# A change to a kernel

A Trainium2 kernel in raw Bass for eight cores. Each change is traced through the code before it is run; then its result is given, and at the end why.

## The inputs

From the reference program:

~~~python
kernel_name = 'mk_conv_seq_d4_conv_nchw512_r2_236206'
~~~

The reference program's inputs, by name, type and shape, before any split over the cores:

~~~text
x: float32 [8, 256, 32, 32]
L0_conv_gn_w: float32 [256]
L0_conv_gn_b: float32 [256]
L0_conv_wq: float32 [256, 256]
L0_conv_bq: float32 [256]
L0_conv_wk: float32 [256, 256]
L0_conv_bk: float32 [256]
L0_conv_wv: float32 [256, 256]
L0_conv_bv: float32 [256]
L0_conv_wp: float32 [256, 256]
L0_conv_bp: float32 [256]
L1_conv_gn_gamma: float32 [256]
L1_conv_gn_beta: float32 [256]
L1_conv_wq: float32 [256, 256]
L1_conv_bq: float32 [256]
L1_conv_wk: float32 [256, 256]
L1_conv_bk: float32 [256]
L1_conv_wv: float32 [256, 256]
L1_conv_bv: float32 [256]
L1_conv_wp: float32 [256, 256]
L1_conv_bp: float32 [256]
L2_conv_Wq: float32 [32, 256]
L2_conv_bq: float32 [32]
L2_conv_Wk: float32 [32, 256]
L2_conv_bk: float32 [32]
L2_conv_Wv: float32 [256, 256]
L2_conv_bv: float32 [256]
L2_conv_gamma: float32 [1]
L3_conv_w_proj: float32 [256, 768]
L3_conv_b_proj: float32 [768]
L3_conv_w_out: float32 [256, 256]
L3_conv_b_out: float32 [256]
~~~

## The kernel

This version passes the check below. Parts that the changes do not touch are left out, as marked.

~~~python
from contextlib import ExitStack
import concourse.bass as bass
from concourse import mybir
F32 = mybir.dt.float32
F32R = mybir.dt.float32r
ALU = mybir.AluOpType
ACT = mybir.ActivationFunctionType
AX_X = mybir.AxisListType.X
CORES = 8
P = 128
C = 256
CT = C // P
N = 1024
NT = N // P
CH = 512
NCH = N // CH
TCH = CH // P
GROUPS = 32
GN_EPS = 1e-6
D = 32
H = 8
HG = P // D
NG = H // HG
ST = 3 * D
SCALE_C = float(C) ** -0.5
SCALE_D = float(D) ** -0.5
DMA = 16
VW = C + 2
BLK = NG * NCH
# ... lines 30 to 33 left out
SINGLES = NCH * PAIRS
# ... lines 35 to 37 left out
PV_BANK, DEN_BANK, MAX_BANK = 3, 4, 5
# ... lines 39 to 48 left out
SMALL = {}
for _l in range(2):
    for _name in ("gn_w", "gn_b", "bq", "bk", "bv", "bp"):
        SMALL[_l, _name] = (len(SMALL) * CT, CT)
_at = len(SMALL) * CT
for _key, _width in (((2, "bv"), CT), ((2, "gamma"), 1), ((2, "bq"), 1), ((2, "bk"), 1), ((3, "b"), 3 * NG), ((3, "b_out"), CT)):
# ... lines 55 to 57 left out
def build(nc, x, consts, small_dram, w_gn, w2, w3, out):
    ctx = ExitStack()
    with ctx:
        def sb(name, shape, dt=F32):
            return ctx.enter_context(nc.sbuf_tensor(name, shape, dt))
        def sem(name):
            return ctx.enter_context(nc.semaphore(name))
        def sems(name, n):
            return [sem(f"{name}{i}") for i in range(n)]
        banks = ctx.enter_context(nc.psum_tensor("banks", [P, 8, CH], F32))
        xa = sb("xa", [P, CT, N])
# ... lines 69 to 72 left out
        PB = 3
        probs = sb("probs", [P, PB, N])
        turned = sb("turned", [P, NCH, 2, NT, CH], F32R)
        q2, k2 = u_hi[0:ST, 0, :], u_hi[0:ST, 1, :]
        raw = sb("raw", [P, 2, 4, CT, C])
        u_w = [sb(f"u_w_{s}", [P, CT, C], F32R) for s in ("hi", "lo")]
        v_w = [sb(f"v_w_{s}", [P, CT, VW], F32R) for s in ("hi", "lo")]
# ... lines 80 to 88 left out
        out_w = sb("out_w", [P, CT, C])
        small = sb("small", [P, NS])
        ident_mean = sb("ident_mean", [P, 2, P])
        ident, gmean = ident_mean[:, 0, :], ident_mean[:, 1, :]
        ones = sb("ones", [P, D])
        bq_wide = sb("bq_wide", [P, 2, CT, P])
        u_b = sb("u_b", [P, 2, CT])
        o_b = sb("o_b", [P, 3, CT])
        t_b = sb("t_b", [P, 2])
        out_b = sb("out_b", [P, CT])
        def col(l, name):
            at, width = SMALL[l, name]
            return small[:, at:at + width]
        stats = sb("stats", [P, CT, NCH, 6])
        mv = sb("mv", [P, CT, 2])
        gm, dm, vv, ve = (sb(n, [P, CT]) for n in ("gm", "dm", "vv", "ve"))
# ... lines 105 to 107 left out
        rstd, gn_s, gn_t = (sb(n, [P, CT]) for n in ("rstd", "gn_s", "gn_t"))
        t_row, row_max, full_max, bias, den, rden = (sb(n, [P, NT]) for n in ("t_row", "row_max", "full_max", "bias", "den", "rden"))
        stacks = [[turned[:, g, 1 - part].rearrange("p (c h) n -> p c h n", c=NCH) for part in range(2)] for g in range(NG)]
        split_at = [a[:, t, :] for a in (u_hi, u_lo) for t in range(CT)]
        split_at += [v.rearrange("p (a j) c -> p a (j c)", a=2)[:, a, :] for v in (v_hi, v_lo) for a in range(2)]
        qk3 = [[(split_at[4 * g + 2 * part], split_at[4 * g + 2 * part + 1]) for part in range(2)] for g in range(NG)]
        v3 = raw[:, 0].rearrange("p a t c -> p (a t c)").rearrange("p (j c) -> p j c", j=NT)
        heads = raw[:, 1].rearrange("p a t c -> p (a t c)").rearrange("p (g n) -> p g n", g=NG)
        probs3 = [h.rearrange("p t n -> p (t n)"), probs[:, 0:2, :].rearrange("p b n -> p (b n)"), raw23[:, 0:HG * CH],
                  sb("probs3a", [P, HG * CH]), sb("probs3b", [P, HG * CH])]
        probs3 = [b.rearrange("p (h n) -> p h n", h=HG) for b in probs3]
        heads_raw = probs[:, 2, 0:CH]
        rden3 = sb("rden3", [P, CH])
        rden_turned = sb("rden_turned", [P, CH // D])
# ... lines 122 to 133 stand in the diff
        stats_made = sem("stats_made")
        mv_made, gmean_made, gvar_in, gvar_made, ve_made, rstd_made, norm_made = (
            sems(n, 2) for n in ("mv_made", "gmean_made", "gvar_in", "gvar_made", "ve_made", "rstd_made", "norm_made"))
        h_made = sems("h_made", 2)
        hi_done, lo_done = sems("hi_done", 4), sems("lo_done", 4)
        u_made, u_hi_done, u_lo_done = sems("u_made", 3), sems("u_hi_done", 3), sems("u_lo_done", 3)
        v_made, v_hi_done, v_lo_done, t_made = sems("v_made", 3), sems("v_hi_done", 3), sems("v_lo_done", 3), sems("t_made", 2)
        s_made, bias_set, exp_done, rden_done, p_done = (sems(n, 3) for n in ("s_made", "bias_set", "exp_done", "rden_done", "p_done"))
        turn_made, turned_hi, turned_lo = sems("turn_made", 3), sems("turned_hi", 3), sems("turned_lo", 3)
        acc_made, x_new = sems("acc_made", 3), sems("x_new", 3)
        unit_made, unit_hi, unit_full, unit_lo = sem("unit_made"), sem("unit_hi"), sem("unit_full"), sem("unit_lo")
        stacked, pool_stacked, ones_placed = sems("stacked", len(STACKS)), sem("pool_stacked"), sem("ones_placed")
        first_made, first_done = sem("first_made"), sem("first_done")
        max3_made, max3_done, head_max_made, rows_made, rows_done = (sem(n) for n in ("max3_made", "max3_done", "head_max_made", "rows_made", "rows_done"))
        rows_placed = sems("rows_placed", BLK)
        ring3_full, ring3_free, pv3_made, pv3_copied = sem("ring3_full"), sem("ring3_free"), sem("pv3_made"), sem("pv3_copied")
        sum3_done, sum3_used, den3_made = sem("sum3_done"), sem("sum3_used"), sem("den3_made")
        inverted, heads_div, proj_made, out_done, stored = (sem(n) for n in ("inverted", "heads_div", "proj_made", "out_done", "stored"))
        def tile(t):
            return slice(t * P, (t + 1) * P)
        def chunk(ch):
            return slice(ch * CH, (ch + 1) * CH)
        def pair(first):
            return banks[:, first:first + 2, :].rearrange("p a n -> p (a n)")
        def value_banks(j2):
            return 4 + 2 * (j2 % 2)
        def turned_half(part, it, half):
            return turned[:, it // TCH, part, half * TCH:(half + 1) * TCH, tile(it % TCH)]
        def turn_bank(half):
            return banks[:, 4 + half, :].rearrange("p (j n) -> p j n", n=P)
# ... lines 164 to 169 stand in the diff
        BESIDE = 2
        LATE = 1
        FIRST_BANK = 2
        START3 = [("unit", 2), ("unit", 3), ("unit", 4), ("unit", 5), ("first", 0), ("unit", 6), ("first", 1), ("unit", 7), ("first", 2),
                  ("unit", 8), ("first", 3), ("unit", 9), ("unit", 10)]
        def unit_bank(n):
            return banks[:, UNIT_BANKS[n % len(UNIT_BANKS)], :]
        def qk_before(n):
# ... lines 178 to 180 left out
        def stack_of(kind, g, ch):
            n = [k == kind and of == g and ch in chunks for k, of, chunks in STACKS].index(True)
            return stacked[n], 3 * DMA * (HG - POOL_HEADS if n == POOL_STACK else HG)
# ... lines 184 to 214 left out
        def stack(eng, n, of_group, done):
            kind, g, chunks = STACKS[n]
            part = "qk".index(kind)
            lo_row, at = (2, 1)[part], slice(chunks[0] * CH, (chunks[-1] + 1) * CH)
            eng.wait_ge(unit_lo, qk_before(unit_index(kind, g, chunks[-1]) + 1))
            for hd in of_group:
                for r in range(3):
                    src = qk3[g][part][r == lo_row][D * hd:D * (hd + 1), at]
                    dst = stacks[g][part][D * r:D * (r + 1), chunks[0]:chunks[-1] + 1, hd, :]
                    src = src.rearrange("p (c n) -> p c n", n=CH)
                    eng.dma_start(dst.bitcast(F32), src.bitcast(F32)).then_inc(done, DMA)
# ... lines 226 to 235 stand in the diff
            sp.dma_start(raw2, w2).then_inc(w2_loaded, DMA)
            sp.dma_start(raw3, w3[:, 0:3]).then_inc(w3_loaded, DMA)
            sp.dma_start(out_w[:, :, :], w3[:, 3]).then_inc(out_w_loaded, DMA)
            def place_rows(n):
                sp.wait_ge(*rows_copied(n))
                dst = stacks[n // NCH][0][ST:ST + 1, n % NCH, :, :].rearrange("p h (t q) -> p (h t) q", q=P)
                sp.dma_start(dst.bitcast(F32), max_rows[n % 2].bitcast(F32)).then_inc(rows_placed[n], DMA)
            for n in range(POOL_STACK):
                stack(sp, n, range(HG), stacked[n])
            stack(sp, POOL_STACK, range(POOL_HEADS, HG), stacked[POOL_STACK])
            place_rows(0)
            for n in range(POOL_STACK + 1, len(STACKS)):
                stack(sp, n, range(HG), stacked[n])
            for n in range(1, BLK):
                place_rows(n)
            for ch in range(NCH):
                for t in range(CT):
                    sp.wait_ge(out_done, CT * ch + t + 1)
                    sp.dma_start(out[:, t, chunk(ch)], xa[:, t, chunk(ch)]).then_inc(stored, DMA)
            sp.wait_ge(stored, DMA * NCH * CT)
        @block.tensor
        def _(pe):
            mm = nc.tensor.matmul
            def mm3(dst, lhs, rhs, first, last):
                for n, (i, j) in enumerate(((0, 0), (0, 1), (1, 0))):
                    ins = mm(dst, lhs[i], rhs[j], start=first and n == 0, stop=last and n == 2)
                return ins
            def halves(both, *at):
                return [b[at] for b in both]
            full = slice(0, P)
            h_both, u_both, v_both = (h_hi, h_lo), (u_hi, u_lo), (v_hi, v_lo)
            def make_u_weights(l):
                pe.wait_ge(wqk_loaded[l], DMA)
                if l:
                    pe.wait_ge(exp_done[l - 1], NT)
                for t in range(CT):
                    for m in range(CT):
                        ins = mm(banks[:, 0, t * C:(t + 1) * C], raw[:, l, 0, m, tile(t)], raw[:, l, 1, m, :], start=m == 0, stop=m == CT - 1)
                ins.then_inc(uw_made[l], 1)
# ... lines 275 to 310 stand in the diff
                    if l < 2:
                        pe.wait_ge(uw_lo_done[l], 1)
# ... lines 313 to 320 stand in the diff
                        for i in range(2):
                            mm(banks[:, k, :], u_w[i][:, t, tile(which)], h_hi[:, t, chunk(ch)], start=t == 0 and i == 0, stop=False)
                    for t in range(CT):
                        pe.wait_ge(lo_done[l], CT * ch + t + 1)
                        ins = mm(banks[:, k, :], u_w[0][:, t, tile(which)], h_lo[:, t, chunk(ch)], start=False, stop=t == CT - 1)
                else:
                    for t in range(CT):
                        pe.wait_ge(lo_done[l], CT * ch + t + 1)
                        ins = mm3(banks[0:ST, k, :], halves(qk_w2, full, which, t), halves(h_both, full, t, chunk(ch)), t == 0, t == CT - 1)
                ins.then_inc(u_made[l], 1)
            def convolve_values(l, j2):
                if j2 == 0 and l == 2:
                    pe.wait_ge(w2_lo, 2)
                if j2 == 0 and l < 2:
# ... lines 335 to 340 stand in the diff
                for e in range(2):
                    for t in range(CT):
                        ins = mm3(banks[:, value_banks(j2) + e, 0:width], halves(h_both, full, t, tile(2 * j2 + e)), halves(w, full, t),
                                  t == 0, t == CT - 1)
                ins.then_inc(v_made[l], 1)
            def scores(l, it):
                if it < 2:
                    pe.wait_ge(u_lo_done[l], 4)
                else:
                    pe.wait_ge(exp_done[l], it - 1)
                for half in range(NCH):
                    dst = banks[:, 2 * (it % 2) + half, :]
                    if l == 2:
                        ins = mm(dst, q2[:, tile(it)], k2[:, chunk(half)], start=True, stop=True)
                    else:
                        for t in range(CT):
                            ins = mm3(dst, halves(u_both, full, t, tile(it)), halves(h_both, full, t, chunk(half)), t == 0, t == CT - 1)
                ins.then_inc(s_made[l], 1)
            def turn(l, it):
                pe.wait_ge(p_done[l], it + 1)
                for half in range(NCH):
# ... lines 362 to 365 left out
                    for j in range(TCH):
                        ins = nc.tensor.transpose(turn_bank(half)[:, j, :], probs[:, it % PB, tile(half * TCH + j)], ident)
                    ins.then_inc(turn_made[l], 1)
            def weigh(l, ch, mt, keys):
                if keys[0] == 0:
                    if mt == 0:
                        pe.wait_ge(turned_lo[l], halves_turned(TCH * (ch + 1) - 1, NCH - 1))
                    if ch == 0:
                        pe.wait_ge(v_lo_done[l], NT // 2)
                    else:
                        pe.wait_ge(x_new[l], mt + 1)
                for jt in keys:
                    ins = mm3(banks[:, 6 + mt, :], halves(v_both, full, jt, tile(mt)), [turned[:, ch, part, jt, :] for part in range(2)],
                              jt == 0, jt == NT - 1)
                if keys[-1] == NT - 1:
                    ins.then_inc(acc_made[l], 1)
            def attend(l):
                all_keys, early, late = range(NT), range(NT // 2), range(NT // 2, NT)
                if l < 2:
                    for k in range(4):
                        convolve_u(l, k)
                        if l == 0 and k < CT:
                            make_v_weights(0, k)
                    convolve_values(l, 0)
                    convolve_values(l, 1)
                else:
                    convolve_u(l, 0)
                    convolve_u(l, 1)
                    convolve_values(l, 0)
                    convolve_values(l, 1)
                    convolve_u(l, 2)
                    convolve_u(l, 3)
                scores(l, 0)
# ... lines 399 to 406 left out
                    weigh(l, 0, 0, all_keys)
                    turn(l, NT - 2)
                else:
                    weigh(l, 0, 0, early)
                    turn(l, NT - 3)
                    weigh(l, 0, 0, late)
                    turn(l, NT - 2)
# ... lines 414 to 434 stand in the diff
            attend(2)
            def convolve3(n):
                kind, g, at = UNITS[n]
                dst = unit_bank(n)
                pe.wait_ge(lo_done[3], CT * ((at if kind != "v" else at // 2) + 1))
                if n == 0:
                    pe.wait_ge(w3_lo, 3)
                if BESIDE <= n < 2 * BESIDE:
                    pe.wait_ge(x_new[2], CT + 1 + n - BESIDE)
# ... lines 444 to 448 left out
                if kind == "v":
                    for e in range(2):
                        for t in range(CT):
                            ins = mm3(dst[:, e * C:(e + 1) * C], halves(h_both, full, t, tile(2 * at + e)), halves(w_qkv3, full, 2, t), t == 0, t == CT - 1)
                else:
                    for t in range(CT):
                        ins = mm3(dst, halves(w_qkv3, full, "qk".index(kind), t, tile(g)), halves(h_both, full, t, chunk(at)), t == 0, t == CT - 1)
                ins.then_inc(unit_made, 1)
            def first_maxima(half, t):
                pe.wait_ge(unit_hi, 1 + unit_index("k", 0, half))
                if half or t:
                    pe.wait_ge(first_done, NCH * (half * TCH + t))
                for hd in range(HG):
                    rows = slice(D * hd, D * (hd + 1))
                    ins = mm(banks[:, FIRST_BANK + hd, :], qk3[0][0][0][rows, tile(t)], qk3[0][1][0][rows, chunk(half)], start=True, stop=True)
                    if hd % 2:
                        ins.then_inc(first_made, 1)
            def row_max3(c):
                n, m = 1 + c // SINGLES, c % SINGLES
                hd, t, half = m // (NCH * TCH), m // NCH % TCH, m % NCH
                g, ch = n // NCH, n % NCH
                if m == 0:
                    pe.wait_ge(*stack_of("q", g, ch))
                    pe.wait_ge(pool_stacked, 3 * POOL_HEADS * DMA)
                    for key_chunk in range(NCH):
                        pe.wait_ge(*stack_of("k", g, key_chunk))
                if c == 0:
                    pe.wait_ge(first_done, 2 * NCH * TCH)
# ... lines 477 to 480 left out
                mm(max_bank(c), stacks[g][0][0:ST, ch, hd, tile(t)], stacks[g][1][0:ST, half, hd, :], start=True, stop=True).then_inc(max3_made, 1)
            def turn_max3(n):
# ... lines 483 to 485 left out
                mm(row_bank(n), head_max[:, n, :], ident, start=True, stop=True).then_inc(rows_turned(n)[0], 1)
            def score3(s, hd):
                n = s // NT
                g, ch, jt = n // NCH, n % NCH, s % NT
                if jt == 0 and hd == 0:
                    if n == 0:
                        pe.wait_ge(unit_full, qk_before(len(UNITS)))
                        pe.wait_ge(unit_hi, len(UNITS))
                        pe.wait_ge(first_done, 2 * NCH * TCH)
                        pe.wait_ge(*stack_of("q", 0, 0))
                        for key_chunk in range(NCH):
                            pe.wait_ge(*stack_of("k", 0, key_chunk))
                    pe.wait_ge(ones_placed, g + 1)
                    pe.wait_ge(rows_placed[n], DMA)
                use, dst = ring("score", s, hd)
# ... lines 501 to 505 left out
                mm(dst, stacks[g][1][0:ST + 1, jt // TCH, hd, tile(jt % TCH)], stacks[g][0][0:ST + 1, ch, hd, :], start=True, stop=True).then_inc(ring3_full, 1)
            def weigh3(s):
# ... lines 508 to 513 left out
                for hd in range(HG):
                    ins = mm(banks[D * hd:D * (hd + 1), PV_BANK, :], v3[:, jt, (n // NCH * HG + hd) * D:(n // NCH * HG + hd + 1) * D],
                             probs3[s % PB3][:, hd, :], start=jt == 0, stop=jt == NT - 1)
                ins.then_inc(pv3_made, 1)
            def add_denominators(s, first, last):
                for hd in range(HG):
                    ins = mm(banks[D * hd:D * (hd + 1), DEN_BANK, :], ones[:, :], probs3[s % PB3][:, hd, :], start=first, stop=last)
                return ins
            def denominators(k):
                n, at = k // (NT // 2), k % (NT // 2)
                pe.wait_ge(sum3_done, k + 1)
                if at == 0 and n:
                    pe.wait_ge(inverted, (DIVIDE_PARTS - 1) * (n - 1) + 1)
                ins = add_denominators(2 * k, at == 0, at == NT // 2 - 1)
                ins.then_inc(sum3_used, 1)
            def project(ch, t, groups):
                pe.wait_ge(heads_div, groups[-1] * NCH + ch + 1)
# ... lines 531 to 534 left out
                for group in groups:
                    ins = mm(proj_bank(t), out_w[:, group, tile(t)], heads[:, group, chunk(ch)], start=group == 0, stop=group == NG - 1)
                if groups[-1] == NG - 1:
                    ins.then_inc(proj_made, 1)
# ... lines 539 to 559 left out
            for s in range(STEPS3):
# ... lines 561 to 574 left out
                if n == BLK - 1 and jt == PROJ_AT:
                    for t in range(CT):
                        project(0, t, range(NG))
            for t in range(CT):
                project(1, t, range(1))
            denominators(STEPS3 // 2 - 2)
            add_denominators(STEPS3 - 2, False, False)
            pe.wait_ge(ring3_free, ring("score", STEPS3 - 1, HG - 1)[0] + 1)
            add_denominators(STEPS3 - 1, False, True).then_inc(den3_made, 1)
            weigh3(STEPS3 - 1)
            for t in range(CT):
                project(1, t, range(1, NG))
# ... lines 587 to 592 stand in the diff
                act.wait_ge(uw_made[l], 1)
                run(u_w[0].rearrange("p t c -> p (t c)"), banks[:, 0, :], ACT.Copy).then_inc(uw_hi_done[l], 1)
            def split_v_weights(l):
                act.wait_ge(vw_made[l], CT)
                run(v_w[0][:, :, :], banks[:, VW_BANK:VW_BANK + CT, 0:VW], ACT.Copy).then_inc(vw_hi_done[l], 1)
            def normalise(l, ch):
                act.wait_ge(norm_made[l], 1)
                for t in range(CT):
                    run(h_hi[:, t, chunk(ch)], xa[:, t, chunk(ch)], ACT.Identity, bias=gn_t[:, t:t + 1], scale=gn_s[:, t:t + 1]).then_inc(hi_done[l], 1)
            def split_input(l, ch, tiles=range(CT)):
                for t in tiles:
                    act.wait_ge(x_new[l - 1], CT * ch + t + 1)
                    run(h_hi[:, t, chunk(ch)], xa[:, t, chunk(ch)], ACT.Copy).then_inc(hi_done[l], 1)
            def split_u(l, k):
                which, ch = k % 2, k // 2
# ... lines 608 to 614 stand in the diff
            def split_values(l, j2):
                act.wait_ge(v_made[l], j2 + 1)
                first = value_banks(j2)
                run(v_hi[:, 2 * j2:2 * j2 + 2, :], banks[:, first:first + 2, 0:C], ACT.Copy).then_inc(v_hi_done[l], 1)
            def exps(l, it):
                act.wait_ge(bias_set[l], it + 1)
                if it >= PB:
                    act.wait_ge(turn_made[l], halves_turned(it - PB, NCH - 1))
                run(probs[:, it % PB, :], pair(2 * (it % 2)), ACT.Exp, bias=bias[:, it:it + 1], scale=SCALE_C if l < 2 else 1.0,
                    accum_out=den[:, it:it + 1]).then_inc(exp_done[l], 1)
            def split_turned(l, it):
                for half in range(NCH):
                    act.wait_ge(turn_made[l], halves_turned(it, half))
                    run(turned_half(0, it, half), turn_bank(half), ACT.Copy).then_inc(turned_hi[l], 1)
            def attend(l):
# ... lines 630 to 649 left out
                for it in range(2, NT):
                    if it > 2:
                        if it >= LAG[l]:
                            split_turned(l, it - LAG[l])
                        exps(l, it)
                    else:
                        exps(l, it)
                        if it >= LAG[l]:
# ... lines 658 to 672 stand in the diff
            split_input(2, 0)
            act.wait_ge(w3_loaded, DMA)
            for part in range(3):
                run(w_qkv3[0][:, part], raw3[:, part], ACT.Copy).then_inc(w3_hi, 1)
            split_input(2, 1)
            attend(2)
            split_input(3, 0)
            def unit_high(n):
                kind, g, at = UNITS[n]
                act.wait_ge(unit_made, n + 1)
                if kind == "v":
                    run(v3[:, 2 * at:2 * at + 2, :].rearrange("p t c -> p (t c)"), unit_bank(n), ACT.Copy).then_inc(unit_hi, 1)
                else:
                    part = "qk".index(kind)
                    run(qk3[g][part][0][:, chunk(at)], unit_bank(n), ACT.Identity, bias=col(3, "b")[:, part * NG + g:part * NG + g + 1]).then_inc(unit_hi, 1)
            def unit_entire(n):
                kind, g, at = UNITS[n]
# ... lines 690 to 694 left out
                run(unit_whole(k), unit_bank(n), ACT.Identity, bias=col(3, "b")[:, part * NG + g:part * NG + g + 1]).then_inc(unit_full, 1)
            def copy_rows(n):
                act.wait_ge(*rows_turned(n))
                if n >= 2:
                    act.wait_ge(rows_placed[n - 2], DMA)
                run(max_rows[n % 2], row_bank(n), ACT.Copy, scale=-1.0).then_inc(rows_copied(n)[0], 1)
            def exp3(s):
# ... lines 702 to 710 left out
                for hd in range(HG):
                    use, src = ring("score", s, hd)
                    act.wait_ge(ring3_full, use + 1)
                    run(probs3[s % PB3][:, hd, :], src, ACT.Exp, scale=SCALE_D).then_inc(ring3_free, 1)
# ... lines 715 to 739 left out
        def _(pool):
            tt = nc.gpsimd.tensor_tensor
            pool.wait_ge(set_for_pool, 1)
            pool.wait_ge(small_loaded, DMA)
            for l in range(2):
                tt(bq_wide[:, l, :, :], ones[:, 0:1].unsqueeze(2).to_broadcast([P, CT, P]), col(l, "bq").unsqueeze(2).to_broadcast([P, CT, P]),
                   ALU.mult).then_inc(bq_wide_set, 1)
            def attend(l):
                for it in range(NT):
                    pool.wait_ge(exp_done[l], it + 1)
                    tt(rden[:, it:it + 1], den[:, it:it + 1], neg_one[:, :], ALU.pow).then_inc(rden_done[l], 1)
                    pool.wait_ge(rden_done[l], it + 1)
                    tt(probs[:, it % PB, :], probs[:, it % PB, :], rden[:, it:it + 1].to_broadcast([P, N]), ALU.mult).then_inc(p_done[l], 1)
            for l in range(3):
                if l < 2:
                    pool.wait_ge(ve_made[l], 1)
                    tt(rstd[:, :], ve[:, :], neg_half[:, :], ALU.pow).then_inc(rstd_made[l], 1)
                if l == 0:
                    pool.wait_ge(w2_loaded, DMA)
                    tt(gamma_wv, raw_v2, col(2, "gamma").to_broadcast([P, CT * C]), ALU.mult).then_inc(gamma_done, 1)
# ... lines 760 to 764 left out
            def unit_low(n):
                kind, g, at = UNITS[n]
# ... lines 767 to 770 left out
                tt(lo[:, chunk(at)], unit_whole(qk_before(n)), hi[:, chunk(at)].bitcast(F32), ALU.subtract).then_inc(unit_lo, 1)
# ... lines 772 to 775 left out
            tt(h_lo[:, 0, chunk(1)], xa[:, 0, chunk(1)], h_hi[:, 0, chunk(1)].bitcast(F32), ALU.subtract).then_inc(lo_done[3], 1)
# ... lines 777 to 781 left out
            for g in range(1, NG):
                place_ones(g)
            def sum_pair(k):
# ... lines 785 to 787 left out
                tt(both, both, other, ALU.add).then_inc(sum3_done, 1)
            def divide_heads(n):
                pool.wait_ge(inverted, (DIVIDE_PARTS - 1) * (n + 1))
                pool.wait_ge(pv3_copied, n + 1)
                tt(heads[:, n // NCH, chunk(n % NCH)], heads_raw, rden3[:, :], ALU.mult).then_inc(heads_div, 1)
# ... lines 793 to 797 left out
        def _(dve):
            tt, ts, stt = nc.vector.tensor_tensor, nc.vector.tensor_scalar, nc.vector.scalar_tensor_tensor
            links = [0]
            def link(ins):
                links[0] += 1
                ins.then_inc(chain, 1)
                dve.wait_ge(chain, links[0])
            nc.vector.memset(neg_half[:, :], -0.5)
            nc.vector.memset(neg_one[:, :], -1.0)
            nc.vector.memset(ones[:, :], 1.0).then_inc(set_for_pool, 1)
            link(nc.vector.memset(neg_scale[:, :], -SCALE_C))
            def statistics(ch, tiles=range(CT)):
                for t in tiles:
                    nc.vector.bn_stats(stats[:, t, ch, :], xa[:, t, chunk(ch)]).then_inc(stats_made, 1)
            def normalise(l):
                dve.wait_ge(stats_made, (l + 1) * CT * NCH)
# ... lines 814 to 833 stand in the diff
                    dve.wait_ge(hi_done[l], part)
                    tt(h_lo[:, t, chunk(ch)], h[:, t, chunk(ch)], h_hi[:, t, chunk(ch)].bitcast(F32), ALU.subtract).then_inc(lo_done[l], 1)
            def split_input(l, ch, tiles=range(CT)):
                for t in tiles:
                    dve.wait_ge(hi_done[l], ch * CT + t + 1)
                    tt(h_lo[:, t, chunk(ch)], xa[:, t, chunk(ch)], h_hi[:, t, chunk(ch)].bitcast(F32), ALU.subtract).then_inc(lo_done[l], 1)
            def split_u_weights(l):
                dve.wait_ge(uw_hi_done[l], 1)
# ... lines 842 to 855 stand in the diff
                if l < 2:
                    stt(out=u_lo[:, which, chunk(ch)], in0=banks[:, k, :], scalar=u_b[:, l, which:which + 1],
                        in1=u_hi[:, which, chunk(ch)].bitcast(F32), op0=ALU.add, op1=ALU.subtract).then_inc(u_lo_done[l], 1)
                else:
                    rows = (slice(2 * D, 3 * D), slice(D, 2 * D))[which]
                    low = u_hi[rows, which, chunk(ch)]
                    stt(out=low, in0=banks[rows, k, :], scalar=col(2, ("bq", "bk")[which])[rows, :], in1=low.bitcast(F32),
                        op0=ALU.add, op1=ALU.subtract).then_inc(u_lo_done[l], 1)
            def split_values(l, j2):
                first = value_banks(j2)
                dve.wait_ge(v_hi_done[l], j2 + 1)
                if l < 2:
                    ts(t_row[:, 2 * j2:2 * j2 + 2].unsqueeze(2), banks[:, first:first + 2, C:C + 1], t_b[:, l:l + 1], None, ALU.add).then_inc(t_made[l], 1)
                tt(v_lo[:, 2 * j2:2 * j2 + 2, :], banks[:, first:first + 2, 0:C], v_hi[:, 2 * j2:2 * j2 + 2, :].bitcast(F32), ALU.subtract).then_inc(v_lo_done[l], 1)
            def row_maximum(l, it):
                at = slice(it, it + 1)
                dve.wait_ge(s_made[l], it + 1)
                link(nc.vector.tensor_reduce(row_max[:, at], pair(2 * (it % 2)), AX_X, ALU.max))
                if l < 2:
                    dve.wait_ge(t_made[l], it // 2 + 1)
                    link(tt(full_max[:, at], row_max[:, at], t_row[:, at], ALU.add))
                    stt(out=bias[:, at], in0=full_max[:, at], scalar=t_row[:, at], in1=neg_scale[:, :], op0=ALU.subtract, op1=ALU.mult).then_inc(bias_set[l], 1)
                else:
                    ts(bias[:, at], row_max[:, at], -1.0, None, ALU.mult).then_inc(bias_set[l], 1)
            def split_turned(l, it):
                for half in range(NCH):
                    dve.wait_ge(turned_hi[l], halves_turned(it, half))
                    tt(turned_half(1, it, half), turn_bank(half), turned_half(0, it, half).bitcast(F32), ALU.subtract).then_inc(turned_lo[l], 1)
            def finish(l, ch, mt):
                dve.wait_ge(acc_made[l], ch * CT + mt + 1)
                stt(out=xa[:, mt, chunk(ch)], in0=banks[:, 6 + mt, :], scalar=o_b[:, l, mt:mt + 1], in1=xa[:, mt, chunk(ch)],
                    op0=ALU.add, op1=ALU.add).then_inc(x_new[l], 1)
            def attend(l):
                if l < 2:
                    if l:
                        split_v_weights(l)
                    for k in range(4):
                        split_u(l, k)
                        if l == 0 and k == 1:
                            split_v_weights(l)
                    split_values(l, 0)
                    split_values(l, 1)
                else:
                    split_u(l, 0)
                    split_u(l, 1)
                    split_values(l, 0)
                    split_values(l, 1)
                    split_u(l, 2)
                    split_u(l, 3)
                row_maximum(l, 0)
# ... lines 906 to 911 left out
                    if l == 2 and it == 2:
                        split_values(l, 3)
                    if it >= LAG[l]:
                        split_turned(l, it - LAG[l])
                if l == 2:
                    split_turned(l, NT - 3)
                finish(l, 0, 0)
# ... lines 919 to 938 stand in the diff
            dve.wait_ge(w2_hi, 2)
            tt(v_w2[1].rearrange("p t c -> p (t c)"), gamma_wv, v_w2[0].rearrange("p t c -> p (t c)").bitcast(F32), ALU.subtract).then_inc(w2_lo, 1)
            for t in range(CT):
                finish(0, 1, t)
                dve.wait_ge(x_new[0], CT + t + 1)
# ... lines 944 to 949 stand in the diff
            for part in range(3):
                dve.wait_ge(w3_hi, part + 1)
                tt(w_qkv3[1][:, part], raw3[:, part], w_qkv3[0][:, part].bitcast(F32), ALU.subtract).then_inc(w3_lo, 1)
            finish(1, 1, 0)
            finish(1, 1, 1)
            split_input(2, 1)
            dve.wait_ge(ob2_done, 1)
            attend(2)
            split_input(3, 0)
            def row_max3(c):
                n, m = 1 + c // SINGLES, c % SINGLES
                dve.wait_ge(max3_made, c + 1)
                nc.vector.tensor_reduce(half_max[:, n % 2, m // NCH, m % NCH:m % NCH + 1], max_bank(c), AX_X, ALU.max).then_inc(max3_done, 1)
# ... lines 963 to 967 left out
            def first_maxima(half, t):
                of_heads = half_max[:, 0, :, half].rearrange("p (h t) -> p h t", h=HG)
                for at in range(0, HG, 2):
                    dve.wait_ge(first_made, NCH * (half * TCH + t) + at // 2 + 1)
                    nc.vector.tensor_reduce(of_heads[:, at:at + 2, t], banks[:, FIRST_BANK + at:FIRST_BANK + at + 2, :], AX_X, ALU.max).then_inc(first_done, 1)
# ... lines 973 to 987 left out
            def divide_last():
# ... lines 989 to 991 left out
                tt(heads[:, n // NCH, chunk(n % NCH)], banks[:, PV_BANK, :], rden3[:, :], ALU.mult).then_inc(heads_div, 1)
            def add_projection(ch, t):
                dve.wait_ge(proj_made, ch * CT + t + 1)
                stt(out=xa[:, t, chunk(ch)], in0=proj_bank(t), scalar=out_b[:, t:t + 1], in1=xa[:, t, chunk(ch)],
                    op0=ALU.add, op1=ALU.add).then_inc(out_done, 1)
# ... lines 997 to 1006 left out
            dve.wait_ge(first_done, 2 * NCH * TCH)
# ... lines 1008 to 1026 left out
def kernel(**inputs):
# ... lines 1028 to 1039 left out
    group_mean = np.kron(np.eye(P // per), np.full((per, per), 1.0 / per)).astype(np.float32)
    arrays["consts"] = np.stack([np.eye(P, dtype=np.float32), group_mean], axis=1)
    small = []
    for l, (gn_w, gn_b) in enumerate((("gn_w", "gn_b"), ("gn_gamma", "gn_beta"))):
        small += [columns(inputs[f"L{l}_conv_{name}"]) for name in (gn_w, gn_b, "bq", "bk", "bv", "bp")]
# ... lines 1045 to 1047 left out
    small += [np.tile(inputs[f"L2_conv_{name}"], P // D).reshape(P, 1) for name in ("bq", "bk")]
    b_heads = inputs["L3_conv_b_proj"].reshape(NG, HG, 3, D)
    small.append(b_heads.transpose(1, 3, 2, 0).reshape(P, 3 * NG))
# ... lines 1051 to 1065 left out
~~~

## The check

Each version is built for the chip and then run in the instruction-level simulator with its race detector on. The run must end, and the outputs must be finite and agree with the reference within bounds. A version can fail by a data race, a semaphore race, a deadlock, NaN or inf, wrong values, a read of memory that it has not written, or a refusal by the build. The simulator fills memory that was never written with NaN and refuses most reads of bytes that still belong to an earlier tile. The race detector takes semaphore waits and drains, with what follows from them, as order. Queue order serves between TensorE's matmuls and transposes, except in the row-tile case below; on another engine it does not order a compute instruction's write after an earlier compute instruction's read, whatever the distance. It also counts as data races, when nothing orders them, two engines on one PSUM bank and 32-partition quadrant, reads included; two matmuls from different row tiles of one tiling mode into one bank and quadrant; and two Pool instructions in which different Q7 cores both read or both write the same 16 partitions, the cores being counted from each operand's start partition. A wait on an engine's compute instruction covers its earlier compute instructions. Most reads of SBUF or PSUM bytes last written under another tensor's name are refused, padding included.

## Change 1, to the kernel above

~~~diff
--- before.py
+++ after.py
@@ -122,12 +122,12 @@
         half_max = sb("half_max", [P, 2, PAIRS, NCH])
         head_max = sb("head_max", [P, BLK, PAIRS])
         max_rows = [w.rearrange("p t c -> p (t c)")[0:PAIRS, 0:P] for w in u_w]
-        consts_loaded, small_loaded, x_loaded = sem("consts_loaded"), sem("small_loaded"), sems("x_loaded", NCH)
+        consts_loaded, small_loaded, x_loaded = sem("consts_loaded"), sem("small_loaded"), sems("x_loaded", CT)
         wqk_loaded, wvp_loaded, w2_loaded, w3_loaded, out_w_loaded = sems("wqk_loaded", 2), sems("wvp_loaded", 2), sem("w2_loaded"), sem("w3_loaded"), sem("out_w_loaded")
         ones_set, set_for_pool, bq_wide_set = sem("ones_set"), sem("set_for_pool"), sem("bq_wide_set")
-        uw_made, vw_made, bias_made = sems("uw_made", 2), sems("vw_made", 2), sems("bias_made", 2)
+        uw_made, vw_made, u_bias_made = (sems(n, 2) for n in ("uw_made", "vw_made", "u_bias_made"))
         uw_hi_done, uw_lo_done, vw_hi_done, vw_lo_done = (sems(n, 2) for n in ("uw_hi_done", "uw_lo_done", "vw_hi_done", "vw_lo_done"))
-        bias_done = sems("bias_done", 2)
+        u_bias_done = sems("u_bias_done", 2)
         gamma_done, ob2_done = sem("gamma_done"), sem("ob2_done")
         w2_hi, w2_lo, w3_hi, w3_lo = sem("w2_hi"), sem("w2_lo"), sem("w3_hi"), sem("w3_lo")
         chain = sem("chain")
@@ -164,6 +164,7 @@
         def halves_turned(it, half):
             return NCH * it + half + 1
         VW_BANK = 4
+        BIAS_BANK, BIAS = 6, 8
         UNITS = [("q", 0, 0), ("k", 0, 0), ("v", 0, 0), ("v", 0, 1), ("k", 0, 1), ("q", 0, 1),
                  ("q", 1, 0), ("k", 1, 0), ("v", 0, 2), ("v", 0, 3), ("k", 1, 1), ("q", 1, 1)]
         UNIT_BANKS = (0, 1, 6, 7)
@@ -226,10 +227,8 @@
         block = ctx.enter_context(nc.Block())
         @block.sync
         def _(sp):
-            for ch in range(NCH):
-                for t in range(CT):
-                    sp.dma_start(xa[:, t, chunk(ch)], x[:, t, chunk(ch)]).then_inc(x_loaded[ch], DMA)
             sp.dma_start(raw[:, 0, 0:2], w_gn[0][:, 0:2]).then_inc(wqk_loaded[0], DMA)
+            sp.dma_start(xa[:, 1, :], x[:, 1, :]).then_inc(x_loaded[1], DMA)
             sp.dma_start(raw[:, 0, 2:4], w_gn[0][:, 2:4]).then_inc(wvp_loaded[0], DMA)
             sp.dma_start(raw[:, 1, 0:2], w_gn[1][:, 0:2]).then_inc(wqk_loaded[1], DMA)
             sp.dma_start(raw[:, 1, 2:4], w_gn[1][:, 2:4]).then_inc(wvp_loaded[1], DMA)
@@ -275,36 +274,39 @@
             def make_v_weights(l, t):
                 if t == 0:
                     pe.wait_ge(wvp_loaded[l], DMA)
+                else:
+                    make_o_bias(l)
                 for m in range(CT):
                     mm(banks[:, VW_BANK + t, 0:C], raw[:, l, 2, m, tile(t)], raw[:, l, 3, m, :], start=m == 0, stop=m == CT - 1)
                 for m in range(CT):
                     ins = mm(banks[:, VW_BANK + t, C:VW], raw[:, l, 0, m, tile(t)], col(l, "bk")[:, m:m + 1].to_broadcast([P, VW - C]), start=m == 0, stop=m == CT - 1)
                 ins.then_inc(vw_made[l], 1)
-            def make_biases(l):
+            def make_u_bias(l):
                 pe.wait_ge(bq_wide_set, l + 1)
-                pe.wait_ge(wvp_loaded[l], DMA)
-                dst = banks[:, 3, :]
+                if l:
+                    pe.wait_ge(x_new[l - 1], CT + 1)
                 for t in range(CT):
                     for m in range(CT):
-                        mm(dst[:, t:t + 1], raw[:, l, 1, m, tile(t)], col(l, "bq")[:, m:m + 1], start=m == 0, stop=m == CT - 1)
+                        mm(banks[:, BIAS_BANK, BIAS + t:BIAS + t + 1], raw[:, l, 1, m, tile(t)], col(l, "bq")[:, m:m + 1], start=m == 0, stop=m == CT - 1)
+                for m in range(CT):
+                    ins = mm(banks[:, BIAS_BANK, BIAS + CT:BIAS + CT + 1], bq_wide[:, l, m, :], col(l, "bk")[:, m:m + 1], start=m == 0, stop=m == CT - 1)
+                ins.then_inc(u_bias_made[l], 1)
+            def make_o_bias(l):
+                dst = banks[:, VW_BANK + 1, VW:]
                 for t in range(CT):
                     for m in range(CT):
-                        mm(dst[:, CT + t:CT + t + 1], raw[:, l, 3, m, tile(t)], col(l, "bv")[:, m:m + 1], start=m == 0, stop=m == CT - 1)
-                for m in range(CT):
-                    ins = mm(dst[:, 2 * CT:2 * CT + 1], bq_wide[:, l, m, :], col(l, "bk")[:, m:m + 1], start=m == 0, stop=m == CT - 1)
+                        mm(dst[:, t:t + 1], raw[:, l, 3, m, tile(t)], col(l, "bv")[:, m:m + 1], start=m == 0, stop=m == CT - 1)
                 if l == 1:
                     pe.wait_ge(out_w_loaded, DMA)
                     for t in range(CT):
                         for g in range(NG):
-                            ins = mm(dst[:, 2 * CT + 1 + t:2 * CT + 2 + t], out_w[:, g, tile(t)], col(3, "b")[:, 2 * NG + g:2 * NG + g + 1],
-                                     start=g == 0, stop=g == NG - 1)
-                ins.then_inc(bias_made[l], 1)
+                            mm(dst[:, CT + t:CT + t + 1], out_w[:, g, tile(t)], col(3, "b")[:, 2 * NG + g:2 * NG + g + 1], start=g == 0, stop=g == NG - 1)
             def group_mean(l):
                 pe.wait_ge(mv_made[l], CT)
                 mm(banks[:, 6, 0:CT], gmean, mv[:, :, 0], start=True, stop=True).then_inc(gmean_made[l], 1)
             def group_variance(l):
                 pe.wait_ge(gvar_in[l], 1)
-                mm(banks[:, 6, 2 * CT:3 * CT], gmean, vv[:, :], start=True, stop=True).then_inc(gvar_made[l], 1)
+                mm(banks[:, 7, 0:CT], gmean, vv[:, :], start=True, stop=True).then_inc(gvar_made[l], 1)
             def convolve_u(l, k):
                 which, ch = k % 2, k // 2
                 if k == 0:
@@ -313,8 +315,6 @@
                     else:
                         pe.wait_ge(w2_lo, 2)
                         pe.wait_ge(exp_done[l - 1], NT)
-                if k == 3 and l < 2:
-                    pe.wait_ge(bias_done[l], 1)
                 if l < 2:
                     for t in range(CT):
                         pe.wait_ge(hi_done[l], CT * ch + t + 1)
@@ -335,6 +335,8 @@
                     pe.wait_ge(vw_lo_done[l], 1)
                 if j2 == 1 and l:
                     pe.wait_ge(x_new[l - 1], CT * NCH)
+                if j2 == 1 and l < 2:
+                    pe.wait_ge(u_bias_done[l], 1)
                 if j2 >= 2:
                     pe.wait_ge(v_lo_done[l], j2 - 1)
                 w, width = (v_w, VW) if l < 2 else (v_w2, C)
@@ -414,21 +416,20 @@
                 weigh(l, 0, 1, early)
                 turn(l, NT - 1)
                 weigh(l, 0, 1, late)
-                if l == 0:
-                    make_u_weights(1)
-                    make_biases(1)
                 if l < 2:
                     weigh(l, 1, 0, all_keys)
                     weigh(l, 1, 1, all_keys)
+            make_u_weights(0)
             pe.wait_ge(consts_loaded, DMA)
             pe.wait_ge(small_loaded, DMA)
             group_mean(0)
             group_variance(0)
-            make_u_weights(0)
-            make_biases(0)
+            make_u_bias(0)
             attend(0)
+            make_u_weights(1)
+            make_u_bias(1)
+            group_mean(1)
             make_v_weights(1, 0)
-            group_mean(1)
             group_variance(1)
             make_v_weights(1, 1)
             attend(1)
@@ -587,6 +588,7 @@
         @block.scalar
         def _(act):
             run = nc.scalar.activation
+            act.dma_start(xa[:, 0, :], x[:, 0, :]).then_inc(x_loaded[0], DMA)
             act.dma_start(ident_mean[:, :, :], consts).then_inc(consts_loaded, DMA)
             act.dma_start(small[:, :], small_dram).then_inc(small_loaded, DMA)
             def split_u_weights(l):
@@ -608,7 +610,7 @@
                 act.wait_ge(u_made[l], k + 1)
                 if l < 2:
                     if k == 0:
-                        act.wait_ge(bias_done[l], 1)
+                        act.wait_ge(u_bias_done[l], 1)
                     run(u_hi[:, which, chunk(ch)], banks[:, k, :], ACT.Identity, bias=u_b[:, l, which:which + 1]).then_inc(u_hi_done[l], 1)
                 else:
                     run((q2, k2)[which][:, chunk(ch)], banks[0:ST, k, :], ACT.Identity, bias=col(2, ("bq", "bk")[which])[0:ST, :]).then_inc(u_hi_done[l], 1)
@@ -658,15 +660,15 @@
                             split_turned(l, it - LAG[l])
                 for it in range(NT - LAG[l], NT):
                     split_turned(l, it)
+            split_u_weights(0)
             normalise(0, 0)
-            split_u_weights(0)
             normalise(0, 1)
             attend(0)
-            split_u_weights(1)
             act.wait_ge(w2_loaded, DMA)
             run(qk_w2[0].rearrange("p a t c -> p (a t c)"), raw_qk2, ACT.Copy).then_inc(w2_hi, 1)
             act.wait_ge(gamma_done, 1)
             run(v_w2[0].rearrange("p t c -> p (t c)"), gamma_wv, ACT.Copy).then_inc(w2_hi, 1)
+            split_u_weights(1)
             normalise(1, 0)
             normalise(1, 1)
             attend(1)
@@ -814,20 +816,28 @@
                 for t in range(CT):
                     nc.vector.bn_aggr(mv[:, t, :], stats[:, t, :, :].rearrange("p a s -> p (a s)")).then_inc(mv_made[l], 1)
                 dve.wait_ge(gmean_made[l], 1)
+                tt(dm[:, :], mv[:, :, 0], banks[:, 6, 0:CT], ALU.subtract).then_inc(chain, 1)
                 nc.vector.tensor_copy(gm[:, :], banks[:, 6, 0:CT])
-                link(tt(dm[:, :], mv[:, :, 0], banks[:, 6, 0:CT], ALU.subtract))
+                links[0] += 1
+                dve.wait_ge(chain, links[0])
                 link(tt(dm[:, :], dm[:, :], dm[:, :], ALU.mult))
                 tt(vv[:, :], dm[:, :], mv[:, :, 1], ALU.add).then_inc(gvar_in[l], 1)
                 dve.wait_ge(gvar_made[l], 1)
-                ts(ve[:, :], banks[:, 6, 2 * CT:3 * CT], GN_EPS, None, ALU.add).then_inc(ve_made[l], 1)
+                ts(ve[:, :], banks[:, 7, 0:CT], GN_EPS, None, ALU.add).then_inc(ve_made[l], 1)
+                if l:
+                    split_u_weights(l)
                 dve.wait_ge(rstd_made[l], 1)
                 link(tt(gn_s[:, :], rstd[:, :], col(l, "gn_w"), ALU.mult))
-                link(tt(gn_t[:, :], gm[:, :], gn_s[:, :], ALU.mult))
-                tt(gn_t[:, :], col(l, "gn_b"), gn_t[:, :], ALU.subtract).then_inc(norm_made[l], 1)
+                for t in range(CT):
+                    ins = stt(out=gn_t[:, t:t + 1], in0=gm[:, t:t + 1], scalar=gn_s[:, t:t + 1], in1=col(l, "gn_b")[:, t:t + 1],
+                              op0=ALU.mult, op1=ALU.subtract, reverse1=True)
+                ins.then_inc(norm_made[l], 1)
                 dve.wait_ge(norm_made[l], 1)
             def split_normalised(l, ch):
                 for t in range(CT):
                     ts(h[:, t, chunk(ch)], xa[:, t, chunk(ch)], gn_s[:, t:t + 1], gn_t[:, t:t + 1], ALU.mult, ALU.add).then_inc(h_made[l], 1)
+                if l == 0 and ch == 0:
+                    split_u_weights(0)
                 for t in range(CT):
                     part = ch * CT + t + 1
                     dve.wait_ge(h_made[l], part)
@@ -842,14 +852,17 @@
                 tt(u_w[1].rearrange("p t c -> p (t c)"), banks[:, 0, :], u_w[0].rearrange("p t c -> p (t c)").bitcast(F32), ALU.subtract).then_inc(uw_lo_done[l], 1)
             def split_v_weights(l):
                 dve.wait_ge(vw_hi_done[l], 1)
+                keep_o_bias(l)
                 tt(v_w[1][:, :, :], banks[:, VW_BANK:VW_BANK + CT, 0:VW], v_w[0][:, :, :].bitcast(F32), ALU.subtract).then_inc(vw_lo_done[l], 1)
-            def keep_biases(l):
-                dve.wait_ge(bias_made[l], 1)
-                nc.vector.tensor_copy(u_b[:, l, :], banks[:, 3, 0:CT])
-                tt(o_b[:, l, :], banks[:, 3, CT:2 * CT], col(l, "bp"), ALU.add)
+            def keep_u_bias(l):
+                dve.wait_ge(u_bias_made[l], 1)
+                nc.vector.tensor_copy(u_b[:, l, :], banks[:, BIAS_BANK, BIAS:BIAS + CT])
+                nc.vector.tensor_copy(t_b[:, l:l + 1], banks[:, BIAS_BANK, BIAS + CT:BIAS + CT + 1]).then_inc(u_bias_done[l], 1)
+            def keep_o_bias(l):
+                src = banks[:, VW_BANK + 1, VW:]
+                tt(o_b[:, l, :], src[:, 0:CT], col(l, "bp"), ALU.add)
                 if l == 1:
-                    tt(out_b[:, :], banks[:, 3, 2 * CT + 1:3 * CT + 1], col(3, "b_out"), ALU.add)
-                nc.vector.tensor_copy(t_b[:, l:l + 1], banks[:, 3, 2 * CT:2 * CT + 1]).then_inc(bias_done[l], 1)
+                    tt(out_b[:, :], src[:, CT:2 * CT], col(3, "b_out"), ALU.add)
             def split_u(l, k):
                 which, ch = k % 2, k // 2
                 dve.wait_ge(u_hi_done[l], k + 1)
@@ -919,20 +932,18 @@
                 split_turned(l, NT - 2)
                 split_turned(l, NT - 1)
                 finish(l, 0, 1)
-            for ch in range(NCH):
-                dve.wait_ge(x_loaded[ch], DMA * CT)
-                statistics(ch)
+            for t in range(CT):
+                dve.wait_ge(x_loaded[t], DMA)
+                for ch in range(NCH):
+                    statistics(ch, [t])
             dve.wait_ge(small_loaded, DMA)
             normalise(0)
             split_normalised(0, 0)
-            split_u_weights(0)
-            keep_biases(0)
+            keep_u_bias(0)
             split_normalised(0, 1)
             attend(0)
             dve.wait_ge(x_new[0], CT)
             statistics(0)
-            split_u_weights(1)
-            keep_biases(1)
             ts(o_b[:, 2, :], col(2, "bv"), col(2, "gamma"), None, ALU.mult).then_inc(ob2_done, 1)
             dve.wait_ge(w2_hi, 1)
             tt(qk_w2[1].rearrange("p a t c -> p (a t c)"), raw_qk2, qk_w2[0].rearrange("p a t c -> p (a t c)").bitcast(F32), ALU.subtract).then_inc(w2_lo, 1)
@@ -944,6 +955,7 @@
                 statistics(1, [t])
             normalise(1)
             split_normalised(1, 0)
+            keep_u_bias(1)
             split_normalised(1, 1)
             attend(1)
             split_input(2, 0)
~~~

### Trace

1. Hunks in order.
- `x_loaded` is sized by CT (2, as NCH was); `bias_made`/`bias_done` become `u_bias_made`/`u_bias_done`.
- `BIAS_BANK, BIAS = 6, 8` is new.
- SP drops the four x loads and loads tile 1 after the first weights; ACT loads tile 0 first on its queue.
- PE: `make_biases` splits into `make_u_bias` (bank 6, columns 8 to 10) and `make_o_bias` (bank 5, columns from 258). `group_variance` moves to bank 7.
- `convolve_u` loses its `bias_done` wait at k == 3; `convolve_values` gains a `u_bias_done` wait at j2 == 1.
- PE order: `make_u_weights(0)` goes first; `make_u_weights(1)` and `make_u_bias(1)` follow `attend(0)`; `group_mean(1)` precedes `make_v_weights(1, 0)`.
- ACT order: `split_u_weights(0)` goes before `normalise(0, 0)`; `split_u_weights(1)` goes after the w2 splits.
- DVE: `dm` precedes the `gm` copy, `gn_t` is made by `stt` with `reverse1`, the weight splits move, the bias keeping splits in two, and the first statistics run by tile.

2. Loading of x. Each `x_loaded[t]` gets one DMA, +16, and DVE waits `x_loaded[t], DMA` before `statistics(ch, [t])` for both chunks. The four `bn_stats` raise `stats_made` to 4, which meets `(l + 1) * CT * NCH` = 4 for l = 0. Other printed readers of xa in layer 0 come after `norm_made[0]`. Each half of xa is therefore loaded before any printed read of it.

3. `make_u_weights(0)` waits `wqk_loaded[0]`, and its operands are only `raw[:, 0, 0]` and `raw[:, 0, 1]`. ACT then meets `uw_made[0]` = 1 before `normalise`. DVE calls `split_u_weights(0)` inside `split_normalised(0, 0)` after its `ts` pair. Could that form a cycle with ACT? ACT's split needs PE alone, and PE's needs one DMA alone, so no. Bank 0 is rewritten by `convolve_u(0, 0)` only after `uw_lo_done[0]`, which follows both the ACT and DVE reads.

4. Bank 6 in layer 0. `group_mean(0)` writes columns 0 and 1; DVE reads them in `dm` and in the `gm` copy, then raises `gvar_in[0]` at `vv`. PE passes `gvar_in` in `group_variance` before it writes bank 6 again in `make_u_bias(0)`. The wait on `vv` covers the earlier `gm` copy as well. `make_u_bias` clears only written bits, as the Trainium skill's PSUM page says of `first_mm`, and its groups run one after another, so columns 8, 9 and 10 all keep their sums. `keep_u_bias(0)` waits `u_bias_made[0]`. The next PE write to bank 6 is `convolve_values(0, 1)`, since `value_banks(1)` is 6; its new `u_bias_done` wait closes that access.

5. Bank 7. DVE reads `ve` from it while PE may be writing bank 6, a different bank. The next PE write to bank 7 is also `convolve_values(l, 1)`, behind `u_bias_done[l]`, whose increment is on a DVE copy later than `ve`. At layer 1, `group_variance(1)` follows `gvar_in[1]`, which follows `finish(0, 1, 1)`, the last DVE read of bank 7.

6. Bank 6 in layer 1. `make_u_bias(1)` waits `x_new[0] >= 3`. Increments 1 and 2 are `finish(0, 0, 0)` and `finish(0, 0, 1)`; the third is `finish(0, 1, 0)`, the reader of bank 6. Can the third be `finish(0, 1, 1)` instead? The DVE loop waits `x_new[0], CT + t + 1` between them, so no. `group_mean(1)` then overwrites columns 0 and 1, and columns 8 to 10 keep their data until `keep_u_bias(1)`. While DVE reads bank 6, PE is on banks 4, 7, 5 and 0 to 3; bank 6 comes back at j2 == 1 behind `u_bias_done[1]`.

7. The removed wait at k == 3 protected bank 3, where biases lived. No printed bias access touches bank 3 now. For l = 1, earlier exp reads are covered by `pe.wait_ge(exp_done[l - 1], NT)` in `make_u_weights(1)`, and DVE row maxima precede those exps through `bias_set`.

8. Bank 5. `make_v_weights(l, 1)` writes 258 onward, then restarts groups in 0:258. The restart clears bits, not the finished o-bias. For l = 0 the run is k = 0, `make_v_weights(0, 0)`; k = 1, `make_v_weights(0, 1)`, so `vw_made[0]` reaches 2. ACT copies 0:VW and raises `vw_hi_done`; only then does DVE read 258 onward in `keep_o_bias`, so ACT and DVE do not meet in bank 5. `vw_lo_done` comes from the later `tt`, and `convolve_values(l, 0)` waits for it before writing banks 4 and 5. For l = 1, columns `CT:2*CT` are filled after `out_w_loaded`, and `wvp_loaded[1]` was waited at t == 0. Turned reads of banks 4 and 5 from layer 0 are behind `turned_lo[0] >= 16`, taken by `weigh(0, 1, 0)`.

9. Bias consumers. ACT waits `u_bias_done[l]` at k == 0 before using `u_b`; DVE's `split_u` follows ACT through `u_hi_done`. `t_b` is used after `v_hi_done`, later in that chain. `o_b` is used in `finish` behind `acc_made`, and PE got there past `vw_lo_done`. `out_b` is used behind `proj_made`. Each read has a semaphore path from its writer.

10. The `chain` rewrite. `dm` increments, `gm` does not, `links[0]` rises by one, and the wait covers `dm`. Is `gm` complete before the `stt` reads it? The next `link` squares `dm` after the `gm` copy, and waiting on it covers earlier DVE work. `gn_s` is linked before it serves as scalar. The `stt` gives in1 minus the product, `gn_b - gm * gn_s`, the old value, provided the builder reads `reverse1` as its name says; no printed line defines it. The increment sits on t = 1 and covers t = 0. All operands start at partition 0.

11. Order around layer 1. ACT does both w2 splits, then waits `uw_made[1]`. DVE waits `w2_hi` 1 and 2, then finishes, then reaches `split_u_weights(1)` in `normalise(1)`. PE's `make_u_weights(1)` needs only exps and a load; `make_u_bias(1)` needs `finish(0, 1, 0)`; `group_mean(1)` needs `bn_aggr`, which precedes DVE's wait on `uw_hi_done[1]`. No printed wait points backwards. `gamma_done` comes from Pool's layer-0 work. `keep_u_bias(1)` needs `u_bias_made[1]`, raised before `group_mean(1)`.

12. Overwriting `u_w` in layer 1: ACT waits `uw_made[1]`, which PE issues after all layer-0 convolutions, and DVE follows `uw_hi_done`. The declarations of `qk_w2` and `h` are left out, so whether their bytes overlay anything cannot be seen.

13. Weighing: no fault found. The riskiest new access is PE's write of biases into bank 6 before layer 1, closed by `pe.wait_ge(x_new[l - 1], CT + 1)`; its later reuse is closed by `pe.wait_ge(u_bias_done[l], 1)`. The remaining doubts are the `reverse1` argument and unseen overlays. The forecast is that the version should pass.

Verdict before the run: it passes the check (chance of passing: 87 in 100).

### Result

The version passed the check. It also gave the right result on a Trainium2 chip.

## Why change 1 passed

A near version failed with a data race:

~~~text
PsumBankConflict: PSUM bank conflict (core 0): PE WRITE(banks) and the earlier DVE READ(banks) both use PSUM bank 6, partitions 0-31, and nothing orders them: the earlier instruction is DVE instruction #14 and engine PE is only synchronized with DVE instructions through #13.
Prior Instruction I-3055 : DVE TensorCopy out=[dt.float32@gm_set:[[2, 128], [1, 2]]] in=[dt.float32@banks_set+3072:[[4096, 128], [1, 2]]] 
[cut]
~~~

From that version to this one (the hunks that bear on the fault; 10 others are left out):

~~~diff
--- before.py
+++ after.py
@@ -308,5 +307,5 @@
             def group_variance(l):
                 pe.wait_ge(gvar_in[l], 1)
-                mm(banks[:, 6, 2 * CT:3 * CT], gmean, vv[:, :], start=True, stop=True).then_inc(gvar_made[l], 1)
+                mm(banks[:, 7, 0:CT], gmean, vv[:, :], start=True, stop=True).then_inc(gvar_made[l], 1)
             def convolve_u(l, k):
                 which, ch = k % 2, k // 2
@@ -822,10 +817,12 @@
                     nc.vector.bn_aggr(mv[:, t, :], stats[:, t, :, :].rearrange("p a s -> p (a s)")).then_inc(mv_made[l], 1)
                 dve.wait_ge(gmean_made[l], 1)
-                link(tt(dm[:, :], mv[:, :, 0], banks[:, 6, 0:CT], ALU.subtract))
+                tt(dm[:, :], mv[:, :, 0], banks[:, 6, 0:CT], ALU.subtract).then_inc(chain, 1)
+                nc.vector.tensor_copy(gm[:, :], banks[:, 6, 0:CT])
+                links[0] += 1
+                dve.wait_ge(chain, links[0])
                 link(tt(dm[:, :], dm[:, :], dm[:, :], ALU.mult))
                 tt(vv[:, :], dm[:, :], mv[:, :, 1], ALU.add).then_inc(gvar_in[l], 1)
-                nc.vector.tensor_copy(gm[:, :], banks[:, 6, 0:CT])
                 dve.wait_ge(gvar_made[l], 1)
-                ts(ve[:, :], banks[:, 6, 2 * CT:3 * CT], GN_EPS, None, ALU.add).then_inc(ve_made[l], 1)
+                ts(ve[:, :], banks[:, 7, 0:CT], GN_EPS, None, ALU.add).then_inc(ve_made[l], 1)
                 if l:
                     split_u_weights(l)
~~~

The tightest place is bank 6 during the group statistics, where PE and DVE alternate on one bank. `tensor_copy(gm...)` reads it between `dm` and the squaring, ahead of the `vv` add that carries `gvar_in[l]`. By the check's rule, a wait on an engine's compute instruction covers its earlier compute instructions, so PE's `pe.wait_ge(gvar_in[l], 1)` covers the copy.

In the near version the copy came after that add. Counting layer 0's printed DVE instructions gives four memsets, four `bn_stats`, two `bn_aggr`, `dm`, the square and `vv`, which is #13; the `gm` copy is #14. That matches the message: PE is synchronized through #13, and the read with output `gm_set` is unordered. The PE instruction is cut; it is likely `group_variance(0)`, which there wrote bank 6 at `2 * CT:3 * CT` right after the wait.

Here the variance also goes to bank 7, and `ve` reads it there. That matters because `make_u_bias(0)` follows on PE with no wait for `ve` and writes bank 6. Left in bank 6, `ve` would likely conflict with it (not run). Bank 7 is next written by `convolve_values(l, 1)`, behind `pe.wait_ge(u_bias_done[l], 1)`, raised by a DVE copy later than `ve`.

The trace in hindsight. The forecast was right. Step 4 decided it: it put the `gm` copy before `vv` and let `gvar_in` cover it, exactly the order the near version lacked. Step 5 closed the other half, `ve` in bank 7 while PE writes bank 6. Step 13 chose the layer 1 bias write as the riskiest access; the near run's conflict is instead at the layer 0 statistics. The pass settles the open `reverse1` doubt of step 10 for value, and shows that the left-out declarations named in step 12 caused no reported fault. Step 10 rested on a guess about `reverse1`, step 12 on left-out lines.

To carry over. When instructions on one engine are reordered around a semaphore increment, check that every read of the shared PSUM bank comes before the increment on which the other engine's next write to that bank waits. Check columns of one bank together, since the bank and quadrant count, not the address.
